# A change to a kernel

A Trainium2 kernel in Tile for eight cores. Each change is traced through the code before it is run; then its result is given, and at the end why.

## The inputs

From the reference program:

~~~python
kernel_name = 'mk_flamingo_gated_d1_seqx_r4_f37d0c'
~~~

The reference program's inputs, by name, type and shape, before any split over the cores:

~~~text
x: bfloat16 [32, 128, 256]
ctx_1024: bfloat16 [32, 128, 256]
g_xattn: bfloat16 [1]
g_ffn: bfloat16 [1]
L0_xattn_w_q: bfloat16 [256, 256]
L0_xattn_b_q: bfloat16 [256]
L0_xattn_w_k: bfloat16 [256, 256]
L0_xattn_b_k: bfloat16 [256]
L0_xattn_w_v: bfloat16 [256, 256]
L0_xattn_b_v: bfloat16 [256]
L0_xattn_w_o: bfloat16 [256, 256]
L0_xattn_b_o: bfloat16 [256]
L0_ffn_W1: bfloat16 [8, 256, 1024]
L0_ffn_b1: bfloat16 [8, 1024]
L0_ffn_W2: bfloat16 [8, 1024, 256]
L0_ffn_b2: bfloat16 [8, 256]
L0_ffn_Wr: bfloat16 [256, 8]
L0_ffn_br: bfloat16 [8]
~~~

## The kernel

This version passes the check below.

~~~python
import concourse.bass as bass
import concourse.tile as tile
from concourse import mybir
from concourse.masks import make_identity
from concourse.libnrt import CoreAddress, get_dma_mask_from_physical, logical_to_physical_core_id
BF = mybir.dt.bfloat16
F32 = mybir.dt.float32
F16 = mybir.dt.float16
I32 = mybir.dt.int32
A = mybir.AluOpType
AF = mybir.ActivationFunctionType
AX = mybir.AxisListType
NEG = -1.0e30
def input_shard_spec():
    s8 = ("core_a", "core_b", "hbm")
    return {"x": (s8, None, None), "ctx_1024": (s8, None, None)}
def gather_to_rank0(tc, cc, out, every, ob):
    nc = tc.nc
    out_v = out.rearrange("(r b) s d -> b s r d", b=4)
    for arm in tc.SwitchCoreId([mybir.EngineType.Pool, mybir.EngineType.SP]):
        r = arm.logical % 8
        first = arm.logical - r
        me = int(arm) % 128
        if r:
            to = logical_to_physical_core_id(first, arm.node_id_4)
            addr = CoreAddress.from_physical(to)
            mask = get_dma_mask_from_physical(me, to)
            for b in range(4):
                cc.remote_dma(every[:, b, r], ob[:, b], remote_sem=cc.sems[b], pid=addr.pnc,
                              routing_id=addr.rid, dma_engine_mask=mask)
        else:
            cc.wait_entry_barrier(synchronizes=[])
            inc = sum(bin(get_dma_mask_from_physical(logical_to_physical_core_id(first + p, arm.node_id_4), me)
                          ).count("1") for p in range(1, 8))
            nc.sync.dma_start(out=out_v[0, :, 0], in_=ob[:, 0])
            for b in range(4):
                cc.wait_inc(cc.sems[b], inc, acquire=[every[:, b]])
                if b:
                    nc.sync.dma_start(out=out_v[b, :, 0], in_=ob[:, b])
                nc.sync.dma_start(out=out_v[b, :, 1:8], in_=every[:, b, 1:8])
def kernel(tc, ins, outs):
    nc = tc.nc
    out = outs[0]
    with (
        tc.tile_pool(name="cst", bufs=1) as cst,
        tc.tile_pool(name="big", bufs=1) as big,
        tc.tile_pool(name="wk", bufs=2) as wk,
    ):
        fr_cm = tc.tile_pool(name="fr", bufs=1)
        fr = fr_cm.__enter__()
        ps_cm = tc.tile_pool(name="ps", bufs=1, space=bass.MemoryType.PSUM)
        ps = ps_cm.__enter__()
        ET = mybir.EngineType
        wn = {k: cst.tile([128, 2, 256], BF, name=f"w{k}n") for k in "qkvo"}
        def load_w(eng, k):
            eng.dma_start(out=wn[k][:], in_=ins[f"L0_xattn_w_{k}"].rearrange("(t p) d -> p t d", p=128))
        load_w(nc.scalar, "k")
        xt = fr.tile([128, 4, 256], BF, name="xt")
        nc.sync.dma_start(out=xt[:], in_=ins["x"].rearrange("b s d -> s b d"))
        g0 = cst.tile([128, 2], BF, name="g0")
        nc.gpsimd.dma_start(out=g0[:, 0:1], in_=ins["g_xattn"][:].unsqueeze(0).to_broadcast([128, 1]))
        nc.gpsimd.dma_start(out=g0[:, 1:2], in_=ins["g_ffn"][:].unsqueeze(0).to_broadcast([128, 1]))
        cx = fr.tile([128, 4, 256], BF, name="cx")
        nc.sync.dma_start(out=cx[:], in_=ins["ctx_1024"].rearrange("b s d -> s b d"))
        mh = cst.tile([128, 4], F32, name="mh")
        nc.vector.memset(mh[:], -0.5)
        warm = cst.tile([128, 4], F32, name="warm")
        nc.scalar.activation(warm[:], mh[:], AF.Tanh)
        load_w(nc.scalar, "q")
        load_w(nc.scalar, "v")
        bqk = cst.tile([4, 2, 4, 16], BF, name="bqk")
        for j, k in enumerate("qk"):
            nc.sync.dma_start(out=bqk[:, j], in_=ins[f"L0_xattn_b_{k}"].rearrange("(m i d) -> m i d", m=4, i=4))
        load_w(nc.sync, "o")
        bor = cst.tile([1, 256], BF, name="bor")
        nc.sync.dma_start(out=bor[:], in_=ins["L0_xattn_b_o"][:].unsqueeze(0))
        bvc = cst.tile([128, 2], BF, name="bvc")
        nc.sync.dma_start(out=bvc[:], in_=ins["L0_xattn_b_v"].rearrange("(t p) -> p t", p=128))
        boc = cst.tile([128, 2], BF, name="boc")
        nc.sync.dma_start(out=boc[:], in_=ins["L0_xattn_b_o"].rearrange("(t p) -> p t", p=128))
        brb = cst.tile([128, 8], BF, name="brb")
        nc.sync.dma_start(out=brb[:], in_=ins["L0_ffn_br"][:].unsqueeze(0).to_broadcast([128, 8]))
        wr = cst.tile([128, 2, 8], BF, name="wr")
        nc.sync.dma_start(out=wr[:], in_=ins["L0_ffn_Wr"].rearrange("(t p) e -> p t e", p=128))
        w1 = [big.tile([128, 2, 1024], BF, name=f"w1_{e}") for e in range(8)]
        w2 = [big.tile([128, 8, 256], BF, name=f"w2_{e}") for e in range(8)]
        b1n = cst.tile([64, 128], BF, name="b1n")
        b2n = cst.tile([8, 256], BF, name="b2n")
        for e in range(8):
            nc.sync.dma_start(out=w1[e][:], in_=ins["L0_ffn_W1"][e].rearrange("(t p) h -> p t h", p=128))
            nc.sync.dma_start(out=w2[e][:], in_=ins["L0_ffn_W2"][e].rearrange("(c p) d -> p c d", p=128))
            if e == 0:
                nc.sync.dma_start(out=b1n[:], in_=ins["L0_ffn_b1"].rearrange("e (c p) -> (e c) p", p=128))
                nc.sync.dma_start(out=b2n[:], in_=ins["L0_ffn_b2"][:])
        kr = {ET.PE: {1: nc.tensor.to_reg(1)}, ET.Activation: {1: nc.scalar.to_reg(1)},
              ET.DVE: {k: nc.vector.to_reg(k) for k in (1, 2, 512)}}
        ident = cst.tile([128, 128], BF, name="ident")
        make_identity(nc, ident[:])
        bpad = cst.tile([4, 2, 4, 32], BF, name="bpad")
        wT = {}
        for k in "kq":
            wT[k] = cst.tile([128, 2, 16, 32], BF, name=f"w{k}T")
            nc.vector.memset(wT[k][:], 0.0)
        nc.vector.memset(bpad[:], 0.0)
        nc.vector.memset(bpad[:, 1, :, 16:17], 1.0)
        wT["v"] = cst.tile([128, 2, 256], BF, name="wvT")
        wT["o"] = cst.tile([128, 2, 256], BF, name="woT")
        NM = [fr.tile([128, 4, 4, 32], BF, name=f"NM{b}") for b in range(4)]
        nc.vector.memset(NM[0][:], 0.0)
        nc.vector.memset(NM[1][:], 0.0)
        ones = cst.tile([128, 128], BF, name="ones")
        crow = cst.tile([128, 256], BF, name="crow")
        row0 = cst.tile([128, 128], BF, name="row0")
        msk = big.tile([128, 5, 8], BF, name="msk")
        mk = cst.tile([128, 128], BF, name="mk")
        mk4 = mk[:].unsqueeze(1).to_broadcast([128, 4, 128])
        mkT = cst.tile([128, 128], BF, name="mkT")
        mkT4 = mkT[:].unsqueeze(1).to_broadcast([128, 4, 128])
        Va = [fr.tile([128, 16, 17], BF, name=f"Va{b}") for b in range(4)]
        io0 = cst.tile([128, 512], F16, name="io0")
        io1 = cst.tile([128, 512], F16, name="io1")
        ut = cst.tile([128, 128], BF, name="ut")
        pid_i = cst.tile([128, 1], F32, name="pid_i")
        AUX = cst.tile([128, 4, 136], BF, name="AUX")
        Ycat = big.tile([128, 2, 1536], BF, name="Ycat")
        RB = big.tile([128, 1536], BF, name="RB")
        xe_t = [big.tile([128, 3, 512], BF, name=f"xe{k}") for k in range(3)]
        ye_t = [big.tile([128, 2, 512], BF, name=f"ye{k}") for k in range(2)]
        tg = cst.tile([128, 2], F32, name="tg")
        cxT = fr.tile([128, 2, 512], BF, name="cxT")
        xnT = fr.tile([128, 2, 512], BF, name="xnT")
        QT = fr.tile([128, 4, 512], BF, name="QT")
        KT = fr.tile([128, 4, 512], BF, name="KT")
        qb = cst.tile([128, 2, 4], F32, name="qb")
        xn = fr.tile([128, 4, 256], BF, name="xn")
        x2 = big.tile([128, 4, 256], F32, name="x2")
        x2n = big.tile([128, 4, 256], BF, name="x2n")
        lg = big.tile([128, 4, 8], F32, name="lg")
        mx = big.tile([128, 4, 8], F32, name="mx")
        nws = cst.tile([128, 8], F32, name="nws")
        M = cst.tile([128, 2, 8], BF, name="M")
        wrg = cst.tile([128, 2, 8], BF, name="wrg")
        lgx = cst.tile([128, 4, 8], F32, name="lgx")
        mv1 = cst.tile([128, 4, 2], F32, name="mv1")
        rs1 = cst.tile([128, 4], F32, name="rs1")
        PTs = [fr.tile([128, 4, 4, 128], BF, name=f"PT{b}") for b in range(4)]
        def pool_constants():
            nc.gpsimd.memset(mk[:], 0.0)
            nc.gpsimd.affine_select(out=mk[:], in_=mk[:], compare_op=A.is_ge, fill=NEG, base=0,
                                    pattern=[[-1, 128]], channel_multiplier=1)
            for b in range(4):
                nc.gpsimd.memset(Va[b][:, :, 16:17], 1.0)
            nc.gpsimd.memset(ones[:], 1.0)
            nc.gpsimd.memset(crow[:], 0.0)
            nc.gpsimd.memset(row0[:], 0.0)
            nc.gpsimd.memset(row0[0:1], 1.0)
            nc.gpsimd.memset(mkT[:], 0.0)
            nc.gpsimd.affine_select(out=mkT[:], in_=mkT[:], compare_op=A.is_ge, fill=NEG, base=0,
                                    pattern=[[1, 128]], channel_multiplier=-1)
            nc.gpsimd.memset(NM[2][:], 0.0)
            nc.gpsimd.memset(NM[3][:], 0.0)
            nc.gpsimd.memset(msk[:, 4], 0.0)
            nc.gpsimd.iota(io0[:], pattern=[[1, 512]], base=0, channel_multiplier=0,
                           allow_small_or_imprecise_dtypes=True)
            nc.gpsimd.iota(io1[:], pattern=[[1, 512]], base=1, channel_multiplier=0,
                           allow_small_or_imprecise_dtypes=True)
            nc.gpsimd.affine_select(out=ut[:], in_=ones[:], compare_op=A.is_gt, fill=0.0, base=0,
                                    pattern=[[1, 128]], channel_multiplier=-1)
            nc.gpsimd.iota(pid_i[:], pattern=[[0, 1]], base=0, channel_multiplier=1,
                           allow_small_or_imprecise_dtypes=True)
            nc.gpsimd.memset(AUX[:], 0.0)
            nc.gpsimd.tensor_copy(AUX[:, :, 32:40], pid_i[:].unsqueeze(1).to_broadcast([128, 4, 8]))
            for j in range(4):
                nc.gpsimd.memset(AUX[:, j, 64:72], float(j))
            for t_ in xe_t:
                nc.gpsimd.memset(t_[:, 2], 0.0)
            for t_ in ye_t:
                nc.gpsimd.memset(t_[:], 0.0)
        def psum(shape, dt, nm, tag):
            return ps.tile(shape, dt, name=nm, tag=tag, bufs={"s": 4, "t": 2, "mm": 2}[tag])
        def rstd(rs, var, n):
            nc.vector.tensor_scalar(rs, var, 1e-5, None, A.add)
            nc.gpsimd.tensor_tensor(rs, rs, mh[:, 0:n], A.pow)
        def ln1_stats(h):
            st1 = wk.tile([128, 2, 6], F32, name="st1", tag="st1")
            j0 = 2 * h
            for j in range(2):
                nc.vector.bn_stats(st1[:, j], xt[:, j0 + j])
            for j in range(2):
                nc.vector.bn_aggr(mv1[:, j0 + j], st1[:, j])
            rstd(rs1[:, j0:j0 + 2], mv1[:, j0:j0 + 2, 1], 2)
        def ln1_apply(h):
            for j in (2 * h, 2 * h + 1):
                nc.vector.tensor_scalar(xn[:, j], xt[:, j], mv1[:, j, 0:1], rs1[:, j:j + 1], A.subtract, A.mult)
        def transpose_pair(src_ap, tag="mm"):
            pt = psum([128, 2, 2, 128], BF, "pt", tag)
            for dt in range(2):
                for j in range(2):
                    nc.tensor.transpose(pt[:, dt, j], src_ap[:, j, dt * 128:(dt + 1) * 128], ident[:])
            return pt
        def halves(dst, h):
            return dst[:, :, 256 * h:256 * h + 256].rearrange("p t (j c) -> p t j c", j=2)
        def heads_evict(k, pt):
            nc.scalar.copy(wT[k][:, :, :, 0:16], pt[:].rearrange("p t j (h d) -> p t (j h) d", d=16))
        def project(k, m, src, tag):
            p = psum([128, 512], F32, "p" + k, tag)
            for t in range(2):
                nc.tensor.matmul(p[:], wT[k][:, t, 4 * m:4 * m + 4], src[:, t], start=t == 0, stop=t == 1)
            return p
        sb, tb, pos_, pxs, st = {}, {}, {}, {}, {}
        def S(b, g):
            tok = slice(128 * b, 128 * b + 128)
            t_ = sb[b, g] = [psum([128, 4, 128], F32, "s", "s") for _ in range(2)]
            for ii in range(2):
                nc.tensor.matmul(t_[ii][:], ident[:], mk4, start=True, stop=False)
            for m in range(4):
                for ii in range(2):
                    r = slice(64 * g + 32 * ii, 64 * g + 32 * ii + 32)
                    nc.tensor.matmul(t_[ii][:, m], QT[r, m, tok], KT[r, m, tok], start=False, stop=m == 3)
        def R(b, i):
            nc.vector.tensor_reduce(NM[b][:, :, i, 16:17], sb[b, i // 2][i % 2][:], axis=AX.X, op=A.max,
                                    negate=True)
        def N(b):
            pn = sb[b, "n"] = psum([128, 4, 128], BF, "pn", "mm")
            for m in range(4):
                nc.tensor.transpose(pn[:, m], NM[b][:, m].rearrange("p i d -> p (i d)"), ident[:])
        def Q(b):
            q2 = sb[b, "q"] = wk.tile([128, 4, 128], BF, name="Q2")
            nc.vector.tensor_tensor(q2[:], sb[b, "n"][:], QT[:, :, 128 * b:128 * b + 128], A.add)
        def T0(b, g, tag):
            t_ = tb[b, g] = [psum([128, 4, 128], F32, "sT", tag) for _ in range(2)]
            for ii in range(2):
                nc.tensor.matmul(t_[ii][:], ident[:], mkT4, start=True, stop=False)
        def T(b, g):
            tok = slice(128 * b, 128 * b + 128)
            pre = (b, g) in tb
            t_ = tb[b, g] if pre else [psum([128, 4, 128], F32, "sT", "t") for _ in range(2)]
            tb[b, g] = t_
            for m in range(4):
                for ii in range(2):
                    r = slice(64 * g + 32 * ii, 64 * g + 32 * ii + 32)
                    nc.tensor.matmul(t_[ii][:, m], KT[r, m, tok], sb[b, "q"][r, m], start=not pre,
                                     stop=m == 3 if pre else True)
        def E(b, g):
            for ii in range(2):
                P = PTs[b][:, 2 * g + ii]
                nc.scalar.activation(P, tb[b, g][ii][:], AF.Exp)
                if b < 3:
                    nc.gpsimd.affine_select(out=P, in_=P, compare_op=A.is_ge, fill=0.0, base=0,
                                            pattern=[[0, 4], [1, 128]], channel_multiplier=-1)
        def V(b):
            po = pos_[b] = psum([128, 16, 17], F32, "po", "mm")
            for i in range(4):
                for m in range(4):
                    nc.tensor.matmul(po[:, 4 * m + i], PTs[b][:, i, m], Va[b][:, 4 * m + i], start=True, stop=True)
        def O(b):
            po = pos_[b]
            ri = wk.tile([128, 16], F32, name="ri")
            nc.vector.reciprocal(ri[:], po[:, :, 16])
            o = st[b, "O"] = wk.tile([128, 16, 16], BF, name="O")
            nc.vector.tensor_tensor(o[:], po[:, :, 0:16], ri[:].unsqueeze(2).to_broadcast([128, 16, 16]), A.mult)
        def P(b):
            o = st[b, "O"]
            pt = psum([128, 2, 128], BF, "ptO", "mm")
            for t in range(2):
                nc.tensor.transpose(pt[:, t], o[:, 8 * t:8 * t + 8].rearrange("p h d -> p (h d)"), ident[:])
            OT = st[b, "OT"] = wk.tile([128, 2, 128], BF, name="OT")
            nc.scalar.copy(OT[:], pt[:])
        def X0(b, tag):
            px = st[b, "px"] = psum([128, 256], F32, "px", tag)
            nc.tensor.matmul(px[:], ident[:], xt[:, b], start=True, stop=False)
            nc.tensor.matmul(px[:], row0[:], crow[:], start=False, stop=False)
        def X(b):
            OT, px = st[b, "OT"], st[b, "px"]
            for t in range(2):
                nc.tensor.matmul(px[:], OT[:, t], wT["o"][:, t], start=False, stop=t == 1)
            pl = st[b, "pl"] = psum([128, 8], F32, "pl", "mm")
            for t in range(2):
                nc.tensor.matmul(pl[:], OT[:, t], M[:, t], start=t == 0, stop=t == 1)
        def B(b):
            px = st[b, "px"]
            st2 = wk.tile([128, 6], F32, name="st2")
            mv2 = st[b, "mv"] = wk.tile([128, 2], F32, name="mv2")
            nc.vector.bn_stats(st2[:], px[:])
            nc.vector.bn_aggr(mv2[:], st2[:])
            rs2 = st[b, "rs"] = wk.tile([128, 1], F32, name="rs2")
            rstd(rs2[:], mv2[:, 1:2], 1)
            nc.vector.scalar_tensor_tensor(lg[:, b], nws[:], mv2[:, 0:1], lgx[:, b], A.mult, A.add)
            nc.vector.tensor_tensor(lg[:, b], lg[:, b], st[b, "pl"][:], A.add)
        def D(b):
            px, mv2, rs2 = st[b, "px"], st[b, "mv"], st[b, "rs"]
            nc.vector.scalar_tensor_tensor(lg[:, b], lg[:, b], rs2[:, 0:1], brb[:], A.mult, A.add)
            nc.vector.max(mx[:, b], lg[:, b])
            nc.vector.tensor_scalar(msk[:, b], lg[:, b], mx[:, b, 1:2], None, A.is_ge)
            nmr = wk.tile([128, 1], F32, name="nmr")
            nc.vector.scalar_tensor_tensor(nmr[:], mv2[:, 0:1], -1.0, rs2[:], A.mult, A.mult)
            nc.scalar.activation(x2n[:, b], px[:], AF.Identity, bias=nmr[:, 0:1], scale=rs2[:, 0:1])
            nc.scalar.copy(x2[:, b], px[:])
        def router_constants():
            pm = psum([128, 8, 8], F32, "pm", "mm")
            for t in range(2):
                for c in range(2):
                    nc.tensor.matmul(pm[:, t], wn["o"][:, c, 128 * t:128 * t + 128], wr[:, c], start=c == 0,
                                     stop=c == 1)
            for c in range(2):
                nc.tensor.matmul(pm[:, 2], ones[:], wr[:, c], start=c == 0, stop=c == 1)
            for b in range(4):
                for c in range(2):
                    nc.tensor.matmul(pm[:, 3 + b], xnT[:, c, 128 * b:128 * b + 128], wr[:, c], start=c == 0,
                                     stop=c == 1)
            nc.scalar.mul(M[:], pm[:, 0:2], tg[:, 0:1])
            nc.scalar.mul(wrg[:], wr[:], tg[:, 0:1])
            nc.vector.tensor_scalar(nws[:], pm[:, 2], -1.0, None, A.mult)
            sd1 = wk.tile([128, 4], F32, name="sd1")
            nc.vector.reciprocal(sd1[:], rs1[:])
            t1 = wk.tile([128, 4, 8], F32, name="t1")
            nc.vector.tensor_tensor(lgx[:], pm[:, 3:7], sd1[:].unsqueeze(2).to_broadcast([128, 4, 8]), A.mult)
            nc.vector.tensor_tensor(t1[:], nws[:].unsqueeze(1).to_broadcast([128, 4, 8]),
                                    mv1[:, :, 0:1].to_broadcast([128, 4, 8]), A.mult)
            nc.vector.tensor_tensor(lgx[:], lgx[:], t1[:], A.subtract)
        def router_constants2():
            pw_ = psum([128, 8], F32, "pw_", "mm")
            for t in range(2):
                nc.tensor.matmul(pw_[:], bvc[:, t:t + 1].to_broadcast([128, 128]), M[:, t], start=t == 0, stop=False)
            for c in range(2):
                nc.tensor.matmul(pw_[:], boc[:, c:c + 1].to_broadcast([128, 128]), wrg[:, c], start=False,
                                 stop=c == 1)
            nc.vector.tensor_tensor(lgx[:], lgx[:], pw_[:].unsqueeze(1).to_broadcast([128, 4, 8]), A.add)
        with tc.manual_schedule(engines={ET.PE, ET.Activation, ET.DVE}):
            for _ in range(6):
                pw0 = psum([128, 512], F32, "pw0", "t")
                nc.tensor.matmul(pw0[:], wT["k"][:, 0, 0:4], wT["k"][:, 0], start=True, stop=True)
            ln1_stats(0)
            ln1_stats(1)
            heads_evict("k", transpose_pair(wn["k"][:]))
            pool_constants()
            pc = [transpose_pair(cx[:, 2 * h:2 * h + 2]) for h in range(2)]
            nc.scalar.copy(halves(cxT[:], 0), pc[0][:])
            nc.vector.tensor_copy(halves(cxT[:], 1), pc[1][:])
            heads_evict("q", transpose_pair(wn["q"][:], "t"))
            nc.vector.tensor_copy(bpad[:, :, :, 0:16], bqk[:])
            pb0 = psum([128, 2, 4], BF, "pb0", "t")
            for j in range(2):
                nc.tensor.transpose(pb0[:, j], bpad[:, j].rearrange("p i d -> p (i d)"), ident[0:4, 0:4])
            ln1_apply(0)
            nc.vector.tensor_scalar(qb[:, 0], pb0[:, 0], 0.25, None, A.mult)
            nc.vector.tensor_copy(qb[:, 1], pb0[:, 1])
            ln1_apply(1)
            def k_evict(m, p, vec=False):
                if vec:
                    nc.vector.tensor_scalar(KT[:, m], p[:], qb[:, 1, m:m + 1], None, A.add)
                else:
                    nc.scalar.activation(KT[:, m], p[:], AF.Identity, bias=qb[:, 1, m:m + 1])
            def q_evict(m, p, vec):
                if vec:
                    nc.vector.tensor_scalar(QT[:, m], p[:], 0.25, qb[:, 0, m:m + 1], A.mult, A.add)
                else:
                    nc.scalar.activation(QT[:, m], p[:], AF.Identity, bias=qb[:, 0, m:m + 1], scale=0.25)
            k_evict(0, project("k", 0, cxT, "s"))
            pxn = [transpose_pair(xn[:, 0:2])]
            nc.vector.tensor_copy(halves(xnT[:], 0), pxn[0][:])
            k_evict(1, project("k", 1, cxT, "s"))
            pxn.append(transpose_pair(xn[:, 2:4]))
            nc.vector.tensor_copy(halves(xnT[:], 1), pxn[1][:])
            pwv = transpose_pair(wn["v"][:])
            nc.vector.tensor_copy(halves(wT["v"][:], 0), pwv[:])
            k_evict(2, project("k", 2, cxT, "s"))
            k_evict(3, project("k", 3, cxT, "s"), vec=True)
            for m in range(4):
                q_evict(m, project("q", m, xnT, "s" if m < 2 else "t"), m % 2 == 1)
            S(0, 0)
            S(0, 1)
            R(0, 0)
            R(0, 1)
            for b in range(4):
                pv = psum([128, 256], F32, "pv", "t")
                for t in range(2):
                    nc.tensor.matmul(pv[:], cxT[:, t, 128 * b:128 * b + 128], wT["v"][:, t], start=t == 0,
                                     stop=t == 1)
                nc.scalar.copy(Va[b][:, :, 0:16], pv[:].rearrange("p (h d) -> p h d", d=16))
            S(1, 0)
            R(0, 2)
            R(0, 3)
            nc.scalar.activation(tg[:], g0[:], AF.Tanh)
            N(0)
            S(1, 1)
            R(1, 0)
            Q(0)
            R(1, 1)
            T(0, 0)
            E(0, 0)
            S(2, 0)
            R(1, 2)
            R(1, 3)
            pwo = transpose_pair(wn["o"][:])
            nc.scalar.mul(halves(wT["o"][:], 0), pwo[:], tg[:, 0:1])
            T(0, 1)
            E(0, 1)
            N(1)
            S(2, 1)
            R(2, 0)
            Q(1)
            R(2, 1)
            T(1, 0)
            E(1, 0)
            pc0 = psum([1, 256], F32, "pc0", "mm")
            for t in range(2):
                nc.tensor.matmul(pc0[:], bvc[:, t:t + 1], wT["o"][:, t], start=t == 0, stop=t == 1)
            nc.vector.scalar_tensor_tensor(crow[0:1], bor[:], tg[0:1, 0:1], pc0[:], A.mult, A.add)
            S(3, 0)
            R(2, 2)
            T(1, 1)
            E(1, 1)
            R(2, 3)
            V(0)
            O(0)
            N(2)
            S(3, 1)
            R(3, 0)
            Q(2)
            P(0)
            T(2, 0)
            E(2, 0)
            R(3, 1)
            router_constants()
            V(1)
            X0(0, "s")
            X(0)
            R(3, 2)
            O(1)
            T(2, 1)
            E(2, 1)
            R(3, 3)
            P(1)
            X0(1, "s")
            router_constants2()
            N(3)
            T0(3, 0, "s")
            B(0)
            Q(3)
            T(3, 0)
            E(3, 0)
            X(1)
            T0(3, 1, "t")
            T(3, 1)
            E(3, 1)
            V(2)
            B(1)
            O(2)
            D(0)
            P(2)
            X0(2, "s")
            X0(3, "s")
            X(2)
            V(3)
            D(1)
            B(2)
            O(3)
            P(3)
            X(3)
            D(2)
            B(3)
            D(3)
        pp = ps.tile([128, 5, 8], F32, name="pp", tag="t", bufs=2)
        nc.tensor.matmul(pp[:], ones[:], msk[:, 4:5].to_broadcast([128, 5, 8]), start=True, stop=False)
        for i in range(4):
            nc.tensor.matmul(pp[:, i + 1:5], ones[:], msk[:, i:i + 1].to_broadcast([128, 4 - i, 8]),
                             start=False, stop=False, skip_group_check=True)
        nc.tensor.matmul(pp[:], ut[:], msk[:], start=False, stop=True)
        ci = big.tile([1, 2, 8], I32, name="ci")
        nc.vector.tensor_scalar(ci[:, 0], pp[0:1, 4], 1.0, None, A.max)
        pos1 = big.tile([128, 4, 8], F32, name="pos1")
        nc.vector.scalar_tensor_tensor(pos1[:], pp[:, 0:4], 1.0, msk[:, 0:4], A.add, A.mult)
        G0 = wk.tile([128, 4, 512], BF, name="G", tag="G", bufs=2)
        for j in range(4):
            nc.vector.tensor_scalar(G0[:, j], io1[:], pos1[:, j, 0:1], None, A.is_equal)
        cb = big.tile([1, 2, 8], F32, name="cb")
        nc.vector.tensor_copy(cb[:, 0], pp[0:1, 4])
        cum = big.tile([1, 8], F32, name="cum")
        nc.vector.tensor_tensor_scan(cum[:], ones[0:1, 0:8], cb[:, 0], 0.0, A.mult, A.add)
        nc.vector.tensor_tensor(cb[:, 1], cum[:], cb[:, 0], A.subtract)
        nc.vector.tensor_scalar(ci[:, 1], cb[:, 1], 1024.0, None, A.min)
        why = "counts and bases come from 0/1 masks over 512 tokens"
        _, cnts = nc.values_load_multi_w_load_instructions(
            ci[:, 0], engines=[ET.PE, ET.Activation, ET.DVE], min_val=1, max_val=512,
            skip_runtime_bounds_check_because=why)
        _, bases = nc.values_load_multi_w_load_instructions(
            ci[:, 1], engines=[ET.DVE], min_val=0, max_val=1024, skip_runtime_bounds_check_because=why)
        ew = big.tile([128, 4, 8], F32, name="ew")
        nc.vector.tensor_tensor(ew[:], lg[:], mx[:, :, 0:1].to_broadcast([128, 4, 8]), A.subtract)
        nc.scalar.activation(ew[:], ew[:], AF.Exp)
        nc.vector.tensor_tensor(ew[:], ew[:], msk[:, 0:4], A.mult)
        sm = big.tile([128, 4], F32, name="sm")
        nc.vector.tensor_reduce(sm[:], ew[:], axis=AX.X, op=A.add)
        nc.vector.reciprocal(sm[:], sm[:])
        nc.vector.tensor_scalar(sm[:], sm[:], tg[:, 1:2], None, A.mult)
        nc.vector.tensor_tensor(AUX[:, :, 0:8], ew[:], sm[:].unsqueeze(2).to_broadcast([128, 4, 8]), A.mult)
        pb1 = ps.tile([128, 64], BF, name="pb1", tag="mm", bufs=2)
        nc.tensor.transpose(pb1[:], b1n[:], ident[0:64, 0:64])
        b1T = cst.tile([128, 64], F32, name="b1T")
        nc.scalar.copy(b1T[:], pb1[:])
        ps_cm.__exit__(None, None, None)
        fr_cm.__exit__(None, None, None)
        bk_cm = tc.tile_pool(name="bk", bufs=1, reuse_waits="tile")
        bk = bk_cm.__enter__()
        ps2_cm = tc.tile_pool(name="ps2", bufs=1, space=bass.MemoryType.PSUM, reuse_waits="tile")
        ps = ps2_cm.__enter__()
        shp = {}
        def set_shapes(e):
            pr, ar, vr = nc.tensor.shape_register(e), nc.scalar.shape_register(e), nc.vector.shape_register(e)
            v2 = nc.vector.shape_register(8 + e)
            one = (kr[ET.DVE][1], kr[ET.DVE][1])
            n1, s5 = (kr[ET.DVE][1], cnts[e]), kr[ET.DVE][512]
            nc.vector.move_shape([vr, v2], [[n1, one, one, one], [n1, (s5, kr[ET.DVE][2]), one, one]])
            for eng, reg, et in ((nc.tensor, pr, ET.PE), (nc.scalar, ar, ET.Activation)):
                k1 = kr[et][1]
                eng.move_shape([reg], [[(k1, cnts[e]), (k1, k1), (k1, k1), (k1, k1)]])
            shp[e] = (pr, ar, vr, v2)
        hTs = {}
        def gather(e):
            set_shapes(e)
            pr, ar, vr, v2 = shp[e]
            G = wk.tile([128, 4, 512], BF, name="G", tag="G", bufs=2) if e else G0
            for j in range(4 if e else 0):
                nc.vector.tensor_scalar(G[:, j].shape_from_register(vr), io1[:].shape_from_register(vr),
                                        pos1[:, j, e:e + 1], None, A.is_equal)
            pg = ps.tile([128, 3, 512], F32, name="pg", tag="pg", bufs=1)
            for k in range(3):
                for j in range(4):
                    lhs = x2n[:, j, 128 * k:128 * k + 128] if k < 2 else AUX[:, j, e:e + 128]
                    nc.tensor.matmul(pg[:, k].shape_from_register(pr), lhs, G[:, j].shape_from_register(pr),
                                     start=j == 0, stop=j == 3)
            xe = xe_t[e % 3]
            nc.vector.tensor_copy(xe[:, 0:2].shape_from_register(v2), pg[:, 0:2].shape_from_register(v2))
            nc.vector.tensor_copy(xe[:, 2].shape_from_register(vr), pg[:, 2].shape_from_register(vr))
            nc.vector.tensor_copy(RB[:, bass.ds(bases[e], 512)], xe[:, 2])
        pys = {}
        def ffn1_chunk(e, c):
            pr, ar, vr, v2 = shp[e]
            xe = xe_t[e % 3]
            if c == 0:
                hTs[e] = wk.tile([128, 8, 512], BF, name="hT", tag="hT", bufs=2)
            ph = ps.tile([128, 512], F32, name="ph", tag="ph", bufs=3)
            for t in range(2):
                nc.tensor.matmul(ph[:].shape_from_register(pr), w1[e][:, t, 128 * c:128 * c + 128],
                                 xe[:, t].shape_from_register(pr), start=t == 0, stop=t == 1)
            nc.scalar.activation(hTs[e][:, c].shape_from_register(ar), ph[:].shape_from_register(ar),
                                 AF.Gelu, bias=b1T[:, 8 * e + c:8 * e + c + 1])
        def ffn2_chunk(e, c):
            pr, ar, vr, v2 = shp[e]
            if c == 0:
                pys[e] = ps.tile([128, 2, 512], F32, name="py", tag="py", bufs=1)
            for t in range(2):
                nc.tensor.matmul(pys[e][:, t].shape_from_register(pr), w2[e][:, c, 128 * t:128 * t + 128],
                                 hTs[e][:, c].shape_from_register(pr), start=c == 0, stop=c == 7)
            if c == 7:
                ye = ye_t[e % 2]
                nc.vector.tensor_copy(ye[:].shape_from_register(v2), pys[e][:].shape_from_register(v2))
                nc.vector.tensor_copy(Ycat[:, :, bass.ds(bases[e], 512)], ye[:])
        def slot_tables():
            pr_ = ps.tile([128, 8, 128], BF, name="pr_", tag="pg", bufs=1)
            for k in range(8):
                nc.tensor.transpose(pr_[:, k], RB[:, 128 * k:128 * k + 128], ident[:])
            nc.vector.tensor_copy(sc[:], pr_[:].rearrange("p k (a c) -> p k a c", c=32)[:, :, 0:3, 0])
            nc.vector.scalar_tensor_tensor(tid[:], sc[:, :, 2], 128.0, sc[:, :, 1], A.mult, A.add)
            for k in range(8):
                nc.vector.tensor_scalar(GT[:, k], io0[:], tid[:, k:k + 1], None, A.is_equal)
        def b2_term(b):
            pw = ps.tile([8, 128], BF, name="pw", tag="ph", bufs=3)
            nc.tensor.transpose(pw[:], AUX[:, b, 0:8], ident[:])
            wT8 = wk.tile([8, 128], BF, name="wT8")
            nc.vector.tensor_copy(wT8[:], pw[:])
            pb = ps.tile([128, 256], F32, name="pb", tag="ph", bufs=3)
            nc.tensor.matmul(pb[:], wT8[:], b2n[:], start=True, stop=True)
            nc.vector.tensor_tensor(x2[:, b], pb[:], x2[:, b], A.add)
        sc = big.tile([128, 8, 3], F32, name="sc")
        tid = big.tile([128, 8], F32, name="tid")
        GT = bk.tile([128, 8, 512], BF, name="GT")
        gather(0)
        gather(1)
        for c in range(8):
            ffn1_chunk(0, c)
        for e in range(8):
            if e + 2 < 8:
                gather(e + 2)
            if e == 6:
                slot_tables()
            for c in range(8):
                if e + 1 < 8:
                    ffn1_chunk(e + 1, c)
                if 2 <= e < 6 and c == 4:
                    b2_term(e - 2)
                ffn2_chunk(e, c)
        Yn = bk.tile([128, 8, 256], BF, name="Yn")
        for k in range(8):
            pt = ps.tile([128, 256], BF, name="ptY", tag="ph", bufs=3)
            for t in range(2):
                nc.tensor.transpose(pt[:, 128 * t:128 * t + 128], Ycat[:, t, 128 * k:128 * k + 128], ident[:])
            if k % 2:
                nc.scalar.mul(Yn[:, k], pt[:], sc[:, k, 0:1])
            else:
                nc.vector.tensor_scalar(Yn[:, k], pt[:], sc[:, k, 0:1], None, A.mult)
        ob = bk.tile([128, 4, 256], BF, name="ob")
        every = bk.tile([128, 4, 8, 256], BF, name="every")
        with tc.collective(replica_groups=[list(range(8))], shared_outs=[every[:]], sems=4) as cc:
            for b in range(4):
                pc = ps.tile([128, 256], F32, name="pc", tag="ph", bufs=3)
                for k in range(8):
                    nc.tensor.matmul(pc[:], GT[:, k, 128 * b:128 * b + 128], Yn[:, k], start=k == 0, stop=k == 7)
                nc.vector.tensor_tensor(ob[:, b], pc[:], x2[:, b], A.add)
            gather_to_rank0(tc, cc, out, every, ob)
        ps2_cm.__exit__(None, None, None)
        bk_cm.__exit__(None, None, None)
~~~

## The check

Each version is built for the chip and then run in the instruction-level simulator with its race detector on. The run must end, and the outputs must be finite and agree with the reference within bounds. A version can fail by a data race, a semaphore race, a deadlock, NaN or inf, wrong values, a read of memory that it has not written, or a refusal by the build. The simulator fills memory that was never written with NaN and refuses most reads of bytes that still belong to an earlier tile. Tile gives a tile its slot at its first write; tiles of one tag take their slots in the order in which the code first writes them, while other ready work may be reordered; a deadlock over slots is found when the kernel is built.

## Change 1, to the kernel above

~~~diff
--- before.py
+++ after.py
@@ -141,6 +141,8 @@
         M = cst.tile([128, 2, 8], BF, name="M")
         wrg = cst.tile([128, 2, 8], BF, name="wrg")
         lgx = cst.tile([128, 4, 8], F32, name="lgx")
+        pms = cst.tile([128, 5, 8], F32, name="pms")
+        pws = cst.tile([128, 8], F32, name="pws")
         mv1 = cst.tile([128, 4, 2], F32, name="mv1")
         rs1 = cst.tile([128, 4], F32, name="rs1")
         PTs = [fr.tile([128, 4, 4, 128], BF, name=f"PT{b}") for b in range(4)]
@@ -245,7 +247,7 @@
             for ii in range(2):
                 P = PTs[b][:, 2 * g + ii]
                 nc.scalar.activation(P, tb[b, g][ii][:], AF.Exp)
-                if b < 3:
+                if (b, g) != (3, 1):
                     nc.gpsimd.affine_select(out=P, in_=P, compare_op=A.is_ge, fill=0.0, base=0,
                                             pattern=[[0, 4], [1, 128]], channel_multiplier=-1)
         def V(b):
@@ -266,14 +268,17 @@
                 nc.tensor.transpose(pt[:, t], o[:, 8 * t:8 * t + 8].rearrange("p h d -> p (h d)"), ident[:])
             OT = st[b, "OT"] = wk.tile([128, 2, 128], BF, name="OT")
             nc.scalar.copy(OT[:], pt[:])
-        def X0(b, tag):
-            px = st[b, "px"] = psum([128, 256], F32, "px", tag)
-            nc.tensor.matmul(px[:], ident[:], xt[:, b], start=True, stop=False)
-            nc.tensor.matmul(px[:], row0[:], crow[:], start=False, stop=False)
+        def X0(h):
+            px = psum([128, 2, 256], F32, "px", "s")
+            nc.tensor.matmul(px[:], ident[:], xt[:, 2 * h:2 * h + 2], start=True, stop=False)
+            nc.tensor.matmul(px[:], row0[:], crow[:].unsqueeze(1).to_broadcast([128, 2, 256]), start=False,
+                             stop=False)
+            for j in range(2):
+                st[2 * h + j, "px"] = px[:, j]
         def X(b):
             OT, px = st[b, "OT"], st[b, "px"]
             for t in range(2):
-                nc.tensor.matmul(px[:], OT[:, t], wT["o"][:, t], start=False, stop=t == 1)
+                nc.tensor.matmul(px, OT[:, t], wT["o"][:, t], start=False, stop=t == 1)
             pl = st[b, "pl"] = psum([128, 8], F32, "pl", "mm")
             for t in range(2):
                 nc.tensor.matmul(pl[:], OT[:, t], M[:, t], start=t == 0, stop=t == 1)
@@ -281,7 +286,7 @@
             px = st[b, "px"]
             st2 = wk.tile([128, 6], F32, name="st2")
             mv2 = st[b, "mv"] = wk.tile([128, 2], F32, name="mv2")
-            nc.vector.bn_stats(st2[:], px[:])
+            nc.vector.bn_stats(st2[:], px)
             nc.vector.bn_aggr(mv2[:], st2[:])
             rs2 = st[b, "rs"] = wk.tile([128, 1], F32, name="rs2")
             rstd(rs2[:], mv2[:, 1:2], 1)
@@ -294,8 +299,8 @@
             nc.vector.tensor_scalar(msk[:, b], lg[:, b], mx[:, b, 1:2], None, A.is_ge)
             nmr = wk.tile([128, 1], F32, name="nmr")
             nc.vector.scalar_tensor_tensor(nmr[:], mv2[:, 0:1], -1.0, rs2[:], A.mult, A.mult)
-            nc.scalar.activation(x2n[:, b], px[:], AF.Identity, bias=nmr[:, 0:1], scale=rs2[:, 0:1])
-            nc.scalar.copy(x2[:, b], px[:])
+            nc.scalar.activation(x2n[:, b], px, AF.Identity, bias=nmr[:, 0:1], scale=rs2[:, 0:1])
+            nc.scalar.copy(x2[:, b], px)
         def router_constants():
             pm = psum([128, 8, 8], F32, "pm", "mm")
             for t in range(2):
@@ -309,23 +314,25 @@
                     nc.tensor.matmul(pm[:, 3 + b], xnT[:, c, 128 * b:128 * b + 128], wr[:, c], start=c == 0,
                                      stop=c == 1)
             nc.scalar.mul(M[:], pm[:, 0:2], tg[:, 0:1])
+            nc.scalar.copy(pms[:], pm[:, 2:7])
             nc.scalar.mul(wrg[:], wr[:], tg[:, 0:1])
-            nc.vector.tensor_scalar(nws[:], pm[:, 2], -1.0, None, A.mult)
-            sd1 = wk.tile([128, 4], F32, name="sd1")
-            nc.vector.reciprocal(sd1[:], rs1[:])
-            t1 = wk.tile([128, 4, 8], F32, name="t1")
-            nc.vector.tensor_tensor(lgx[:], pm[:, 3:7], sd1[:].unsqueeze(2).to_broadcast([128, 4, 8]), A.mult)
-            nc.vector.tensor_tensor(t1[:], nws[:].unsqueeze(1).to_broadcast([128, 4, 8]),
-                                    mv1[:, :, 0:1].to_broadcast([128, 4, 8]), A.mult)
-            nc.vector.tensor_tensor(lgx[:], lgx[:], t1[:], A.subtract)
-        def router_constants2():
             pw_ = psum([128, 8], F32, "pw_", "mm")
             for t in range(2):
                 nc.tensor.matmul(pw_[:], bvc[:, t:t + 1].to_broadcast([128, 128]), M[:, t], start=t == 0, stop=False)
             for c in range(2):
                 nc.tensor.matmul(pw_[:], boc[:, c:c + 1].to_broadcast([128, 128]), wrg[:, c], start=False,
                                  stop=c == 1)
-            nc.vector.tensor_tensor(lgx[:], lgx[:], pw_[:].unsqueeze(1).to_broadcast([128, 4, 8]), A.add)
+            nc.scalar.copy(pws[:], pw_[:])
+        def router_constants2():
+            nc.vector.tensor_scalar(nws[:], pms[:, 0], -1.0, None, A.mult)
+            sd1 = wk.tile([128, 4], F32, name="sd1")
+            nc.vector.reciprocal(sd1[:], rs1[:])
+            t1 = wk.tile([128, 4, 8], F32, name="t1")
+            nc.vector.tensor_tensor(lgx[:], pms[:, 1:5], sd1[:].unsqueeze(2).to_broadcast([128, 4, 8]), A.mult)
+            nc.vector.tensor_tensor(t1[:], nws[:].unsqueeze(1).to_broadcast([128, 4, 8]),
+                                    mv1[:, :, 0:1].to_broadcast([128, 4, 8]), A.mult)
+            nc.vector.tensor_tensor(t1[:], pws[:].unsqueeze(1).to_broadcast([128, 4, 8]), t1[:], A.subtract)
+            nc.vector.tensor_tensor(lgx[:], lgx[:], t1[:], A.add)
         with tc.manual_schedule(engines={ET.PE, ET.Activation, ET.DVE}):
             for _ in range(6):
                 pw0 = psum([128, 512], F32, "pw0", "t")
@@ -368,19 +375,23 @@
             k_evict(3, project("k", 3, cxT, "s"), vec=True)
             for m in range(4):
                 q_evict(m, project("q", m, xnT, "s" if m < 2 else "t"), m % 2 == 1)
+            def VV(b, tag):
+                pv = psum([128, 256], F32, "pv", tag)
+                for t in range(2):
+                    nc.tensor.matmul(pv[:], cxT[:, t, 128 * b:128 * b + 128], wT["v"][:, t], start=t == 0,
+                                     stop=t == 1)
+                nc.scalar.copy(Va[b][:, :, 0:16], pv[:].rearrange("p (h d) -> p h d", d=16))
             S(0, 0)
             S(0, 1)
             R(0, 0)
             R(0, 1)
-            for b in range(4):
-                pv = psum([128, 256], F32, "pv", "t")
-                for t in range(2):
-                    nc.tensor.matmul(pv[:], cxT[:, t, 128 * b:128 * b + 128], wT["v"][:, t], start=t == 0,
-                                     stop=t == 1)
-                nc.scalar.copy(Va[b][:, :, 0:16], pv[:].rearrange("p (h d) -> p h d", d=16))
+            VV(0, "t")
+            VV(1, "t")
             S(1, 0)
             R(0, 2)
             R(0, 3)
+            VV(2, "mm")
+            VV(3, "mm")
             nc.scalar.activation(tg[:], g0[:], AF.Tanh)
             N(0)
             S(1, 1)
@@ -393,9 +404,9 @@
             R(1, 2)
             R(1, 3)
             pwo = transpose_pair(wn["o"][:])
-            nc.scalar.mul(halves(wT["o"][:], 0), pwo[:], tg[:, 0:1])
             T(0, 1)
             E(0, 1)
+            nc.scalar.mul(halves(wT["o"][:], 0), pwo[:], tg[:, 0:1])
             N(1)
             S(2, 1)
             R(2, 0)
@@ -403,63 +414,60 @@
             R(2, 1)
             T(1, 0)
             E(1, 0)
-            pc0 = psum([1, 256], F32, "pc0", "mm")
-            for t in range(2):
-                nc.tensor.matmul(pc0[:], bvc[:, t:t + 1], wT["o"][:, t], start=t == 0, stop=t == 1)
-            nc.vector.scalar_tensor_tensor(crow[0:1], bor[:], tg[0:1, 0:1], pc0[:], A.mult, A.add)
             S(3, 0)
             R(2, 2)
+            R(2, 3)
+            pc0 = psum([1, 256], F32, "pc0", "mm")
+            for t in range(2):
+                nc.tensor.matmul(pc0[:], bvc[:, t:t + 1], wT["o"][:, t], start=t == 0, stop=t == 1)
             T(1, 1)
             E(1, 1)
-            R(2, 3)
             V(0)
-            O(0)
+            nc.vector.scalar_tensor_tensor(crow[0:1], bor[:], tg[0:1, 0:1], pc0[:], A.mult, A.add)
             N(2)
             S(3, 1)
             R(3, 0)
             Q(2)
-            P(0)
+            O(0)
+            R(3, 1)
             T(2, 0)
             E(2, 0)
-            R(3, 1)
-            router_constants()
+            P(0)
+            X0(0)
             V(1)
-            X0(0, "s")
-            X(0)
             R(3, 2)
-            O(1)
             T(2, 1)
             E(2, 1)
             R(3, 3)
+            O(1)
+            X(0)
             P(1)
-            X0(1, "s")
-            router_constants2()
             N(3)
-            T0(3, 0, "s")
-            B(0)
+            X0(1)
+            T0(3, 1, "s")
             Q(3)
+            router_constants()
             T(3, 0)
             E(3, 0)
-            X(1)
-            T0(3, 1, "t")
             T(3, 1)
             E(3, 1)
+            router_constants2()
+            B(0)
+            X(1)
             V(2)
+            O(2)
             B(1)
-            O(2)
+            P(2)
             D(0)
-            P(2)
-            X0(2, "s")
-            X0(3, "s")
+            V(3)
+            O(3)
+            D(1)
+            P(3)
             X(2)
-            V(3)
-            D(1)
+            X(3)
             B(2)
-            O(3)
-            P(3)
-            X(3)
+            B(3)
             D(2)
-            B(3)
             D(3)
         pp = ps.tile([128, 5, 8], F32, name="pp", tag="t", bufs=2)
         nc.tensor.matmul(pp[:], ones[:], msk[:, 4:5].to_broadcast([128, 5, 8]), start=True, stop=False)
~~~

### Trace

1. The hunks in order.
 - New `cst` tiles `pms` [128,5,8] and `pws` [128,8], both F32: 160 + 32 bytes per partition.
 - `E` runs the Pool `affine_select` for all (b,g) except (3,1).
 - `X0(h)` makes one tag "s" tile [128,2,256] F32 for two batches; `st[b,"px"]` becomes the view `px[:, j]`, and `X`, `B`, `D` drop `[:]`.
 - `router_constants` copies `pm[:, 2:7]` into `pms`, then fills `pw_` and copies it into `pws`; the DVE arithmetic moves into `router_constants2`.
 - `VV(b, tag)` replaces the value loop, with batches 2 and 3 in tag "mm".
 - The `wT["o"]` evict moves below `E(0,1)`.
 - The tail order is rewritten: `pc0`/`crow`, `O`, `P`, `X0`, `X`, `router_constants`, `router_constants2`, `B`, `D`.

2. The paired `px`. 2 × 256 × 4 = 2048 bytes, exactly one bank, and 512 output columns, the limit for one matmul. The moving operand `xt[:, 2*h:2*h+2]` is 2 × 256 per partition. The first matmul has `start=True` over the whole bank, so has_written is set on all 512 columns. `X(0)` then adds with `start=False` into columns 0..255 and `X(1)` into 256..511. No second `start` touches that bank, so neither half loses its sum. `B(0)` reads half 0 while `X(1)` may write half 1 of the same bank. Is that a collision? Tile serialises two engines on one bank within a tensor, which covers it.

3. Masking of batch 3. The old code called `T0(3,0,"s")` and `T0(3,1,"t")`; now only `T0(3,1,"s")` remains. For (3,0), `pre` is False, so each `m` has `start=True`, no mask is added, and `(b, g) != (3, 1)` sends `E(3,0)` through the select. For (3,1) the mask matmul is present and the select is skipped. Each score block is masked exactly once.

4. Tag "s" slots (4). `S(3,0)` takes the slots freed by `R(2,0)`, `R(2,1)`. `S(3,1)` takes those of `R(2,2)`, `R(2,3)`, which now both precede it. `X0(0)` needs `R(3,0)`: it precedes. `X0(1)` needs `R(3,1)`, and `T0(3,1,"s")` two tiles from `R(3,2)`, `R(3,3)`: all precede. Peak is 2 `px` + 2 `sT` = 4. No cycle here.

5. Tag "t" (2). `VV(0)` and `VV(1)` follow the evicts of q2, q3. `T(0,0)` follows their copies; each later `T(b,g)` follows the previous `E`. `T(3,0)` follows `E(2,1)`. Closed by program order.

6. Tag "mm" (2). `VV(2)`, `VV(3)` are released by ScalarE copies issued before `tg`. `N(0)`, `pwo`, `N(1)`, `pc0`, `V(0)`, `N(2)` each find a released slot: `pc0` is read by the `crow` instruction ahead of `N(2)`, and `pwo` by the `wT["o"]` evict ahead of `pc0`. Then `P(0)` takes the slot of `po` 0 after `O(0)`, `V(1)` that of `pn` 2 after `Q(2)`, and `pl` of `X(0)` that of `ptO` 0. `pl` 0 stays live until `B(0)`. The other slot carries `P(1)`, `N(3)`, `pm`, `pw_` in turn, released by the `OT` copy, by `Q(3)`, and by the `M`/`pms` copies. Free-pool allocation lets those four share one slot, so no deadlock follows from slots.

7. `crow` before `X0(0)`. `crow[0:1]` is written on DVE before `N(2)`; `pc0` needs `wT["o"]`, evicted after `E(0,1)`. Both precede `X0(0)`. Rows 1..127 come from Pool's memset. Written in time.

8. `M` before `X`. Who writes `M` before its first read? The only writer is `nc.scalar.mul(M[:], pm[:, 0:2], tg[:, 0:1])` inside `router_constants`. The readers are `nc.tensor.matmul(pl[:], OT[:, t], M[:, t], ...)` in `X` and the `bvc` matmuls in `router_constants`. Old order: `router_constants()`, `V(1)`, `X0(0, "s")`, `X(0)`. New order, read line by line: `P(0)`, `X0(0)`, `V(1)`, `R(3, 2)`, `T(2, 1)`, `E(2, 1)`, `R(3, 3)`, `O(1)`, `X(0)`, `P(1)`, `N(3)`, `X0(1)`, `T0(3, 1, "s")`, `Q(3)`, `router_constants()`. `X(0)` is now traced ahead of the only write of `M`.

9. Could something repair that order? The block is `manual_schedule` for PE and Activation, so PE meets the `pl` matmul of `X(0)` before the `pm` matmuls from which `M` is computed. Dependencies follow traced order: the read comes first, so the later write becomes a write-after-read on it, not its producer. No memset of `M` exists, unlike `crow` or `AUX`. `cst` has one buffer and `M` has its own name, so no earlier tile left valid data there. The `pl` matmul reads [128,2,8] bf16 that nothing has written, on every schedule; the tile has not even had the first write that gives it a slot.

10. Consequence if it went on: NaN in `pl` 0 enters `lg[:, 0]` through `B(0)`, after the unwritten read itself. `X(1)`, `X(2)`, `X(3)` all follow `router_constants()` and are sound in their reads of `M`.

11. Remaining new names. `pms` and `pws` are written by ScalarE before `router_constants2` reads them. `nws` and `lgx` are written there, ahead of `B(0)`. Algebra: lgx = pms·sd1 + (pws − nws·mean), equal to the old pm·sd1 − nws·mean + pw. `wrg` is written before the `boc` matmuls. The VectorE operands are SBUF, so at most one PSUM input holds.

12. Ranking. Slots, banks, masks and algebra close. The read of `M` in `X(0)` before its only write is certain and precedes any NaN downstream. A refusal while tracing the tile would be the same fault caught earlier. The forecast is a failure by a read of never-written memory.

Verdict before the run: it reads memory that it has not written, or goes out of bounds (chance of passing: 3 in 100).

### Result

The version read memory that it had not written, or went out of bounds.

~~~text
concourse.bass_interp.WorkerFailure: Worker process crashed during simulation: 1 (exit code 1), 2 (exit code 1), 3 (exit code 1), 4 (exit code 1), 5 (exit code 1), 6 (exit code 1), 7 (exit code 1), 8 (exit code 1)
Worker 1 raised RuntimeError: Attempt to read data for sbuf tensor M_241 (id: 83) accessed memory that's uninitialized
(The other workers' errors are in this exception's `raised`, and on stderr.)
~~~

## Why change 1 failed

Another version passed the same check. Against the failing version:

~~~diff
--- before.py
+++ after.py
@@ -272,13 +272,13 @@
             px = psum([128, 2, 256], F32, "px", "s")
             nc.tensor.matmul(px[:], ident[:], xt[:, 2 * h:2 * h + 2], start=True, stop=False)
             nc.tensor.matmul(px[:], row0[:], crow[:].unsqueeze(1).to_broadcast([128, 2, 256]), start=False,
-                             stop=False)
+                             stop=True)
             for j in range(2):
                 st[2 * h + j, "px"] = px[:, j]
         def X(b):
             OT, px = st[b, "OT"], st[b, "px"]
             for t in range(2):
-                nc.tensor.matmul(px, OT[:, t], wT["o"][:, t], start=False, stop=t == 1)
+                nc.tensor.matmul(px, OT[:, t], wT["o"][:, t], start=False, stop=t == 1, skip_group_check=True)
             pl = st[b, "pl"] = psum([128, 8], F32, "pl", "mm")
             for t in range(2):
                 nc.tensor.matmul(pl[:], OT[:, t], M[:, t], start=t == 0, stop=t == 1)
@@ -434,6 +434,7 @@
             E(2, 0)
             P(0)
             X0(0)
+            router_constants()
             V(1)
             R(3, 2)
             T(2, 1)
@@ -446,7 +447,6 @@
             X0(1)
             T0(3, 1, "s")
             Q(3)
-            router_constants()
             T(3, 0)
             E(3, 0)
             T(3, 1)
~~~

`X(0)` runs `nc.tensor.matmul(pl[:], OT[:, t], M[:, t], ...)`. The only writer of `M` is `nc.scalar.mul(M[:], pm[:, 0:2], tg[:, 0:1])` in `router_constants`. The original kernel called `router_constants()` just before `V(1)`, `X0(0, "s")`, `X(0)`, and that position protected the same lines. The change moved the call past `X(0)`, `P(1)`, `N(3)`, `X0(1)`, `T0(3, 1, "s")` and `Q(3)`. Under `manual_schedule` PE keeps the written order. Tile takes its dependencies from that order, so the later write is no producer for the earlier read.

The message names the tensor, `M_241`, as `uninitialized`. It names no instruction; the first `pl` matmul of `X(0)` is the likely reader. All eight workers crashed; the text is printed for worker 1 alone.

The repair puts `router_constants()` directly after `X0(0)` and deletes the late call, which restores write before read: a cure, not a silencing. The deciding rule, that a tile's write must be traced before its reads, comes from the code's order and the message.

A chip would be harmed (not run): nothing else initialises `M`, so `pl` would hold products with leftover SBUF bytes. `B(0)` adds them to `lg[:, 0]`, corrupting batch 0's expert choice and weights.

The trace in hindsight. The forecast was right, by the right cause. Step 8 decided it by listing the calls between the old and new places of `router_constants()`; step 9 excluded an earlier writer. 

Recounted: `pms` 160 and `pws` 32 bytes, `px` 2048 bytes, four "s" tiles at the peak, and the "t" and "mm" releases all agree. Step 6 guesses which particular "mm" slot `P(0)` and `V(1)` receive; its conclusion does not depend on that.

The result settles the doubt about `M` and that the build finished. Step 2 did not consider an accumulation-group check on the split `px`; the passing version sets `stop=True` and `skip_group_check=True` there. The failing form was built without them, but its run stopped at `M`, so no run shows whether a complete run needs them.

To carry over. When calls are reordered inside a `manual_schedule` block, list for each moved function the tiles it alone writes, and check that every reader still comes after it in the new sequence.
